# A change to a kernel

A Trainium2 kernel in raw Bass. Each change is traced through the code before it is run; then its result is given, and at the end why.

## The inputs

From the reference program:

~~~python
kernel_name = 'mk_gnn_ffn_d4_gnn_r8_32a928'
~~~

The reference program's inputs, by name, type and shape:

~~~text
x: float32 [256, 768]
src: int32 [4096]
dst: int32 [4096]
edge_type_3: int32 [4096]
L0_gnn_query_embs: float32 [8, 64, 768]
L0_gnn_W_rel1: float32 [3, 768, 768]
L0_gnn_W_root1: float32 [768, 768]
L0_gnn_b1: float32 [768]
L0_gnn_W_rel2: float32 [3, 768, 768]
L0_gnn_W_root2: float32 [768, 768]
L0_gnn_b2: float32 [768]
L0_gnn_Wg: float32 [768, 1536]
L0_gnn_bg: float32 [768]
L0_gnn_Wq: float32 [768, 1536]
L0_gnn_bq: float32 [768]
L0_ffn_g1: float32 [768]
L0_ffn_b1: float32 [768]
L0_ffn_g2: float32 [768]
L0_ffn_b2: float32 [768]
L0_ffn_Wr: float32 [768]
L0_ffn_br: float32 []
L0_ffn_Wq: float32 [768, 768]
L0_ffn_bq: float32 [768]
L0_ffn_Wk: float32 [768, 768]
L0_ffn_bk: float32 [768]
L0_ffn_Wv: float32 [768, 768]
L0_ffn_bv: float32 [768]
L0_ffn_Wo: float32 [768, 768]
L0_ffn_bo: float32 [768]
L0_ffn_Wm: float32 [768, 768]
L0_ffn_bm: float32 [768]
L0_ffn_W1: float32 [768, 384]
L0_ffn_bf1: float32 [384]
L0_ffn_W2: float32 [384, 768]
L0_ffn_bf2: float32 [768]
L1_gnn_W1: float32 [768, 1024]
L1_gnn_a_src1: float32 [4, 256]
L1_gnn_a_dst1: float32 [4, 256]
L1_gnn_b1: float32 [1024]
L1_gnn_g1: float32 [1024]
L1_gnn_be1: float32 [1024]
L1_gnn_Wr1: float32 [768, 1024]
L1_gnn_br1: float32 [1024]
L1_gnn_W2: float32 [1024, 768]
L1_gnn_a_src2: float32 [1, 768]
L1_gnn_a_dst2: float32 [1, 768]
L1_gnn_b2: float32 [768]
L1_gnn_g2: float32 [768]
L1_gnn_be2: float32 [768]
L1_gnn_Wr2: float32 [1024, 768]
L1_gnn_br2: float32 [768]
L1_ffn_Wr: float32 [8, 768]
L1_ffn_Wi: float32 [8, 384, 768]
L1_ffn_bi: float32 [8, 384]
L1_ffn_Wo: float32 [8, 768, 384]
L1_ffn_bo: float32 [8, 768]
L2_gnn_W1: float32 [1024, 768]
L2_gnn_att_src1: float32 [8, 128]
L2_gnn_att_dst1: float32 [8, 128]
L2_gnn_b1: float32 [1024]
L2_gnn_W2: float32 [768, 1024]
L2_gnn_att_src2: float32 [1, 768]
L2_gnn_att_dst2: float32 [1, 768]
L2_gnn_b2: float32 [768]
L2_ffn_gate_w: float32 [8, 768]
L2_ffn_gate_b: float32 [8]
L2_ffn_W1: float32 [8, 768, 768]
L2_ffn_B1: float32 [8, 768]
L2_ffn_W3: float32 [8, 768, 768]
L2_ffn_B3: float32 [8, 768]
L2_ffn_W2: float32 [8, 384, 768]
L2_ffn_B2: float32 [8, 768]
L2_ffn_Ws1: float32 [768, 768]
L2_ffn_Bs1: float32 [768]
L2_ffn_Ws3: float32 [768, 768]
L2_ffn_Bs3: float32 [768]
L2_ffn_Ws2: float32 [384, 768]
L2_ffn_Bs2: float32 [768]
L3_gnn_W: float32 [64, 64]
L3_gnn_attn_l: float32 [1, 12, 64]
L3_gnn_attn_r: float32 [1, 12, 64]
L3_gnn_W_res: float32 [64, 64]
L3_ffn_W_qkv: float32 [2304, 768]
L3_ffn_b_qkv: float32 [2304]
L3_ffn_W_gate: float32 [8, 768]
L3_ffn_b_gate: float32 [8]
L3_ffn_A: float32 [8, 16, 768]
L3_ffn_B_lora: float32 [8, 2304, 16]
L3_ffn_W_proj: float32 [768, 768]
L3_ffn_b_proj: float32 [768]
~~~

## The kernel

This version passes the check below. Parts that the changes do not touch are left out, as marked.

~~~python
from contextlib import ExitStack
import concourse.bass as bass
from concourse import mybir
P = 128
F32 = mybir.dt.float32
BF16 = mybir.dt.bfloat16
I32 = mybir.dt.int32
ALU = mybir.AluOpType
ACT = mybir.ActivationFunctionType
AX = mybir.AxisListType
N = 256
D = 768
KT = 6
NSLOT = 4
SLOT = 4608
NROW = 3
BIG = -1.0e30
NEDGE_T = 32
COLS = {}
MARKS = []
def _cols():
    at = 0
    for name, n in [
        ("g0b1", 6), ("g0b2", 6), ("g0bg", 6), ("g0bq", 6),
        ("f0g1", 6), ("f0b1", 6), ("f0g2", 6), ("f0b2", 6), ("f0Wr", 6), ("f0bq", 6), ("f0bk", 6),
        ("f0bf1", 3), ("f0br", 1),
        ("g1g1", 8), ("g1be1", 8), ("g1br1", 8),
        ("f1bi", 24), ("f1Wr", 48),
        ("f2gw", 48), ("f2gb", 8), ("f2B1", 48), ("f2B3", 48), ("f2Bs1", 6), ("f2Bs3", 6),
        ("g3BD", 256), ("f3bq", 6), ("f3bk", 6), ("f3gw", 48), ("f3gb", 8),
        ("ident", 128), ("iota", 768), ("pidx", 2), ("lt8", 64), ("eps", 1),
    ]:
        COLS[name] = (at, n)
        at += n
    return at
NCOL = _cols()
class Queue:
    def __init__(self, sem):
        self.sem, self.count, self.items = sem, 0, []
    def do(self, fn, *after):
        self.count += 1
        self.items.append((after, fn, self.sem, 1))
        return (self.sem, self.count)
    def quiet(self, fn, *after):
        self.items.append((after, fn, None, 0))
    def dma(self, fn, sem, *after):
        self.items.append((after, fn, sem, 16))
    def emit(self, eng):
        seen = {}
        for after, fn, sem, inc in self.items:
            for s, v in after:
                if seen.get(id(s), 0) < v:
                    eng.wait_ge(s, v)
                    seen[id(s)] = v
            ins = fn(eng)
            if sem is not None:
                ins.then_inc(sem, inc)
class Bank:
    def __init__(self, t):
        self.t, self.free = t, ()
class Slot:
    def __init__(self, ap, sem):
        self.ap, self.sem, self.loads, self.free = ap, sem, 0, ()
def build(nc, dr, out, dbg=None):
    ctx = ExitStack()
    with ctx:
        def sb(name, n, dt=F32):
            return ctx.enter_context(nc.sbuf_tensor(name, [P, n], dt))
        def newsem(name):
            return ctx.enter_context(nc.semaphore(name))
        banks = [Bank(ctx.enter_context(nc.psum_tensor(f"ps{i}", [P, 512], F32))) for i in range(8)]
        ring = [Slot(sb(f"w{i}", SLOT), newsem(f"s_w{i}")) for i in range(NSLOT)]
        rows = [Slot(sb(f"r{i}", 1024), newsem(f"s_r{i}")) for i in range(NROW)]
        X = sb("X", 1536)
        XN = sb("XN", 1536)
        XTt = sb("XT", 1536)
        cp = sb("cp", NCOL)
        Cn = sb("Cn", 512)
        NM = sb("NM", 512)
# ... lines 80 to 82 left out
        SM = sb("SM", 3072)
        WK = sb("WK", 18432)
        s_v, s_s, s_g, s_t = newsem("s_v"), newsem("s_s"), newsem("s_g"), newsem("s_t")
        s_x, s_c, s_e, s_q, s_out, s_dbg = (newsem(n) for n in ("s_x", "s_c", "s_e", "s_q", "s_out", "s_dbg"))
        V, S, G, T, L = Queue(s_v), Queue(s_s), Queue(s_g), Queue(s_t), Queue(None)
        L2 = S
        x3 = X[:, :].rearrange("p (m f) -> p m f", m=2)
        xn3 = XN[:, :].rearrange("p (m f) -> p m f", m=2)
        XT = XTt[:, :].rearrange("p (k n) -> p k n", k=KT)
        AhT = AhTt[:, :].rearrange("p (r k n) -> p r k n", r=3, k=2)
        Cn3, NM3, C13, NM13 = (t[:, :].rearrange("p (m s) -> p m s", m=2) for t in (Cn, NM, C1, NM1))
        def col(name, i=0, n=None):
            a, w = COLS[name]
            return cp[:, a + i:a + i + (w - i if n is None else n)]
        ident = col("ident")
        sm_at = [0]
        def small(n):
            a = sm_at[0]
            sm_at[0] += n
            assert sm_at[0] <= 3072
            return SM[:, a:a + n]
        def wk(_at, **kw):
            n = 1
            for v in kw.values():
                n *= v
            names = list(kw)
            v = WK[:, _at:_at + n]
            if len(names) == 1:
                return v
            return v.rearrange("p (%s) -> p %s" % (" ".join(names), " ".join(names)),
                               **{k: kw[k] for k in names[:-1]})
        turn = [0, 0]
        def load(name, width, index=None):
            s = ring[turn[0] % NSLOT]
            turn[0] += 1
            src = dr[name] if index is None else dr[name][index]
            L.dma(lambda e, s=s, src=src: e.dma_start(s.ap[:, 0:width], src), s.sem, *s.free)
            s.loads += 1
            s.tok = (s.sem, 16 * s.loads)
            return s
        def wv(s, a, kt, n):
            return s.ap[:, a:a + kt * n].rearrange("p (k n) -> p k n", k=kt)
        def load_row(name, width, parts=None):
            s = rows[turn[1] % NROW]
            turn[1] += 1
            if parts is None:
                L.dma(lambda e, s=s: e.dma_start(s.ap[:, 0:width], dr[name].partition_broadcast(P)), s.sem, *s.free)
            else:
                L.dma(lambda e, s=s: e.dma_start(s.ap[0:parts, 0:width], dr[name]), s.sem, *s.free)
            s.loads += 1
            s.tok = (s.sem, 16 * s.loads)
            return s
        bt = [0]
        def bank():
            b = banks[bt[0] % 8]
            bt[0] += 1
            return b
        def mm(b, o, pairs, after, first=True, last=True):
            n = len(pairs)
            tok = None
            for i, (l, r) in enumerate(pairs):
                a = tuple(after) + tuple(b.free) if i == 0 else ()
                fn = lambda e, l=l, r=r, st=(i == 0 and first), sp=(i == n - 1 and last): e.matmul(
                    o, l, r, start=st, stop=sp, skip_group_check=not (first and last))
                if i == n - 1:
                    tok = T.do(fn, *a)
                else:
                    T.quiet(fn, *a)
            return tok
        def tr(b, o, i, after):
            n = i.shape[0]
            return T.do(lambda e: e.transpose(o, i, ident[0:n, 0:n]), *after, *b.free)
        ev = [0]
        def copy(o, i, *after):
            ev[0] += 1
            if ev[0] % 2:
                return S.do(lambda e: e.activation(o, i, ACT.Copy), *after)
            return V.do(lambda e: e.tensor_copy(o, i), *after)
        def act(o, i, f, *after, bias=0.0, scale=1.0, accum=None):
            kw = dict(bias=bias, scale=scale)
            if accum is not None:
                kw["accum_out"] = accum
            return S.do(lambda e: e.activation(o, i, f, **kw), *after)
        def tt(o, a, b, op, *after, q=None):
            return (q or V).do(lambda e: e.tensor_tensor(o, a, b, op), *after)
        def ts(o, a, s1, s2, op0, op1, *after, q=None):
            if op1 is None:
                return (q or V).do(lambda e: e.tensor_scalar(o, a, s1, None, op0), *after)
            return (q or V).do(lambda e: e.tensor_scalar(o, a, s1, s2, op0, op1), *after)
        def stt(o, a, s, b, op0, op1, *after):
            return V.do(lambda e: e.scalar_tensor_tensor(out=o, in0=a, scalar=s, in1=b, op0=op0, op1=op1), *after)
        def red(o, a, op, *after, negate=None):
            if negate:
                return V.do(lambda e: e.tensor_reduce(o, a, AX.X, op, negate=True), *after)
            return V.do(lambda e: e.tensor_reduce(o, a, AX.X, op), *after)
        def ln(src, dst, F, after, dst_free=()):
            half = F // 2
            ag = small(4).rearrange("p (m a) -> p m a", m=2)
            rs = small(2)
            sts = [small(12), small(12)]
            for m in range(2):
                for c in range(2):
                    t = V.do(lambda e, m=m, c=c: e.bn_stats(
                        sts[m][:, 6 * c:6 * c + 6], src[:, m, c * half:(c + 1) * half]), *per_tile(after, m))
                t = V.do(lambda e, m=m: e.bn_aggr(ag[:, m, :], sts[m]), t)
            t = act(rs, ag[:, :, 1], ACT.Sqrt, t, bias=col("eps"))
            t = V.do(lambda e: e.reciprocal(rs, rs), t)
            return [V.do(lambda e, m=m: e.tensor_scalar(
                dst[:, m, 0:F], src[:, m, 0:F], ag[:, m, 0:1], rs[:, m:m + 1], ALU.subtract, ALU.mult), t, *dst_free)
                for m in range(2)]
        def per_tile(after, m):
            return after[m] if isinstance(after, tuple) else after
        def to_T(src, kt, dst, after, evac=None, dst_free=()):
            bs = [bank() for _ in range(kt // 2)]
            for m in range(2):
                for k in range(kt):
                    b, h = bs[k // 2], (k % 2) * 256
                    t = tr(b, b.t[:, h + m * P:h + (m + 1) * P], src[:, m, k * P:(k + 1) * P], per_tile(after, m))
                    if m and k % 2:
                        b.tok = t
            toks = []
            for k in range(0, kt, 2):
                b = bs[k // 2]
                if evac is not None:
                    r = [evac(k + h, b.t[:, h * 256:h * 256 + 256], b.tok) for h in range(2)]
                    b.free = tuple(r)
                    toks += r
                else:
                    t = copy(dst[:, k:k + 2, :], b.t[:, :].rearrange("p (k n) -> p k n", k=2), b.tok, *dst_free)
                    b.free = (t,)
                    toks += [t, t]
            return toks
        def lin_node(lhs, after, w, wtok, n, evac, extra=None):
            toks, t = [], None
            for m in range(2):
                for c0 in range(0, n, 512):
                    c1 = min(n, c0 + 512)
                    b = bank()
                    o = b.t[:, 0:c1 - c0]
                    pairs = [(l[:, m * P:(m + 1) * P], r[:, c0:c1]) for l, r in zip(lhs, w)]
                    if extra is not None:
                        pairs.append(extra(m, c0, c1))
                    t = mm(b, o, pairs, tuple(after) + tuple(wtok))
                    r = evac(m, c0, c1, o, t)
                    b.free = (r,)
                    toks.append(r)
            return toks, t
        def lin_T(w, f, rhs, after, n=256):
            b = bank()
            o = b.t[:, 0:n]
            t = mm(b, o, [(l[:, f * P:(f + 1) * P], r) for l, r in zip(w, rhs)], after)
            return b, o, t
        def pair(lt, *more):
            return ([lt[0], *more], [lt[1], *more])
        def tiles(v, k):
            return [v[:, i, :] for i in range(k)]
        MARKS.append(("adj", len(T.items)))
        S.dma(lambda e: e.dma_start(cp[:, :], dr["cols"]), s_c)
        ctok = (s_c, 16)
        S.dma(lambda e: e.dma_start(x3, dr["x"].rearrange("(m p) f -> p m f", p=P)), s_x)
        ei = wk(16640, a=96).bitcast(I32)
        S.dma(lambda e: e.dma_start(ei, dr["edges"]), s_e)
        qT = wk(0, k=6, n=512)
        S.dma(lambda e: e.dma_start(wk(0, n=3072), dr["queries"]), s_q)
        ef = wk(16736, a=96)
        et = V.do(lambda e: e.tensor_copy(ef, ei), (s_e, 16))
        dcode = wk(16832, a=32)
        et = stt(dcode, ef[:, 64:96], 256.0, ef[:, 32:64], ALU.mult, ALU.add, et)
        NB = 4
        oh = [wk(14592 + 512 * i, a=512).bitcast(BF16) for i in range(NB)]
        acc = [bank() for _ in range(6)]
        ufree = [()] * NB
        iota = col("iota")
        for c in range(NEDGE_T):
            u = oh[c % NB]
            t1 = ts(u[:, 0:256], iota[:, 0:256], ef[:, c:c + 1], None, ALU.is_equal, None, et, ctok, *ufree[c % NB])
            t2 = ts(u[:, 256:1024], iota, dcode[:, c:c + 1], None, ALU.is_equal, None, et, ctok, *ufree[c % NB])
            for j in range(6):
                fn = lambda e, j=j, u=u, c=c: e.matmul(
                    acc[j].t[:, 0:256], u[:, 256 + j * P:256 + (j + 1) * P], u[:, 0:256],
                    start=(c == 0), stop=(c == NEDGE_T - 1))
                if j == 5:
                    t = T.do(fn, t1, t2)
                else:
                    T.quiet(fn, t1, t2)
            ufree[c % NB] = (t,)
        Cr = wk(13056, r=3, m=2, n=256)
        cnt = small(6)
        crt = []
        for j in range(6):
            r, m = divmod(j, 2)
            a = copy(Cr[:, r, m, :], acc[j].t[:, 0:256], t)
            acc[j].free = (a,)
            crt.append(a)
        a = red(cnt, wk(13056, j=6, n=256), ALU.add, *crt)
        a = tt(Cn3, Cr[:, 0, :, :], Cr[:, 1, :, :], ALU.add, *crt)
        ctot = tt(Cn3, Cn3, Cr[:, 2, :, :], ALU.add, a)
        a = ts(cnt, cnt, 1.0, None, ALU.max, None, ctot)
        a = V.do(lambda e: e.reciprocal(cnt, cnt), a)
        Cj = wk(13056, j=6, n=256)
        a = tt(Cj, Cj, cnt.unsqueeze(2).broadcast_to((P, 6, 256)), ALU.mult, a)
        aht = []
        for r in range(3):
            b = bank()
            for k in range(2):
                for m in range(2):
                    t = tr(b, b.t[:, k * 256 + m * P:k * 256 + (m + 1) * P], Cr[:, r, m, k * P:(k + 1) * P], (a,))
            t = copy(AhT[:, r, :, :], b.t[:, :].rearrange("p (k n) -> p k n", k=2), t)
            b.free = (t,)
            aht.append(t)
        nmt = ts(NM[:, :], Cn[:, :], 0.0, BIG, ALU.is_equal, ALU.mult, ctot)
        t = V.do(lambda e: e.tensor_copy(C1[:, :], Cn[:, :]), ctot)
        for m in range(2):
            t = tt(C13[:, m, m * P:(m + 1) * P], C13[:, m, m * P:(m + 1) * P], ident, ALU.add, t, ctok)
        c1t = ts(NM1[:, :], C1[:, :], 0.0, BIG, ALU.is_equal, ALU.mult, t)
        MARKS.append(("L0gnn", len(T.items)))
        lt = ln(x3, xn3, D, [(s_x, 16), ctok])
        xtt = to_T(xn3, KT, XT, pair(lt, ctok))
        qgT = wk(3072, k=6, n=512)
        w = load("Wgq", SLOT)
        wt = tiles(wv(w, 0, 6, 768), 6)
        qgt = []
        for f in range(6):
            b, o, t = lin_T(wt, f, tiles(qT, 6), [w.tok, (s_q, 16)], n=512)
            t2 = act(qgT[:, f, :], o, ACT.Identity, t, ctok, bias=col("g0bg", f, 1))
            b.free = (t2,)
            qgt.append(t2)
        w.free = (t,)
        hT = wk(6144, k=6, n=256)
        hgT = wk(7680, k=6, n=256)
        qiT = wk(9216, k=6, n=256)
        aT = wk(10752, k=6, n=256)
        ahT = wk(12288, r=3, k=6, n=256)
        TB = [wk(12288 + 2048 * i, n=32, l=64) for i in range(3)]
        def rgcn(hN, hNt, hTin, hTt, rel, root, bcol, out_free):
            at = {}
            for r in range(3):
# ... lines 320 to 331 left out
            for i in range(4):
                w = load(root, SLOT) if i == 0 else load(rel, SLOT, i - 1)
                W = wv(w, 0, 6, 768)
                for f in range(6):
                    b, h = bs[f // 2], (f % 2) * 256
                    for k in range(6):
                        rhs = hTin[:, k, :] if i == 0 else ahT[:, i - 1, k, :]
                        aft = []
                        if k == 0:
                            aft = [w.tok] + (list(b.free) + list(hTt) if i == 0 else [])
                        if i > 0 and f == 0:
                            aft.append(at[i - 1, k])
                        fn = lambda e, b=b, h=h, W=W, k=k, f=f, rhs=rhs, st=(i == 0 and k == 0 and f % 2 == 0), \
                            sp=(i == 3 and k == 5): e.matmul(
                            b.t[:, h:h + 256], W[:, k, f * P:(f + 1) * P], rhs, start=st, stop=sp,
                            skip_group_check=True)
                        if k == 5:
                            t = T.do(fn, *aft)
                        else:
                            T.quiet(fn, *aft)
# ... lines 352 to 364 left out
        def gate(ht):
# ... lines 366 to 375 left out
            for f in range(6):
                for bb in range(8):
                    i = tbi[0] % 3
                    tbi[0] += 1
                    B = TB[i]
# ... lines 381 to 404 left out
        ht, _ = rgcn(xn3, lt, XT, xtt, "Wrel1", "Wroot1", "g0b1", [])
# ... lines 406 to 417 left out
        ht, _ = rgcn(xn3, hnt, hT, [r], "Wrel2", "Wroot2", "g0b2", last_red)
# ... lines 419 to 431 left out
        dbg_after = []
        def snapshot(toks):
            if dbg is None:
                return []
            i = ndbg[0]
            ndbg[0] += 1
            L.dma(lambda e: e.dma_start(dbg[i].rearrange("(m p) f -> p m f", p=P), x3), s_dbg, *toks)
            return [(s_dbg, 16 * ndbg[0])]
        xt = list(xt) + snapshot(xt)
        def attention(qTv, kTv, vv, after, E0, ctx_out):
# ... lines 442 to 446 left out
            def scores(h):
# ... lines 448 to 456 left out
                E = Eb[h % 3]
# ... lines 458 to 465 left out
            def turn_p(h):
                b = bank()
                E = Eb[h % 3]
                for k in range(2):
                    for m in range(2):
                        t = tr(b, b.t[:, k * 256 + m * P:k * 256 + (m + 1) * P], E[:, m, k * P:(k + 1) * P],
                               (st[h],))
                efree[h % 3] = (t,)
                t = copy(Pb[h % 3], b.t[:, :].rearrange("p (k n) -> p k n", k=2), t, *pfree[h % 3])
                b.free = (t,)
                st[h] = t
# ... lines 477 to 498 left out
        lt = ln(x3, xn3, D, xt)
        HN = wk(0, m=2, f=768)
# ... lines 501 to 508 left out
        b.free = (srt,)
# ... lines 510 to 514 left out
        b.free = (t,)
# ... lines 516 to 536 left out
        b.free = (mrt,)
# ... lines 538 to 542 left out
        b.free = (mtt,)
# ... lines 544 to 560 left out
        for name, dst, bc in (("f0Wq", qA, "f0bq"), ("f0Wk", kA, "f0bk")):
# ... lines 562 to 568 left out
            w.free = (t,)
        w = load("f0Wv", SLOT)
        rb = load_row("f0bv", 768)
        vt, t = lin_node(tiles(nT, 6), nt, tiles(wv(w, 0, 6, 768), 6), [w.tok], 768,
                         lambda m, c0, c1, p, t: tt(vA[:, m, c0:c1], p, rb.ap[:, c0:c1], ALU.add, t, rb.tok))
        w.free, rb.free = (t,), tuple(vt)
        ctt = attention(qA, kA, vA, [*qk, *vt], 10752, lambda k, p, t: tt(
            ct[:, k, :], p, mrow[:, 0, :], ALU.mult, t, mrt))
        wo, wm = load("f0Wo", SLOT), load("f0Wm", SLOT)
        rb = load_row("f0bom", 768, parts=2)
        hx = wk(0, m=2, f=768)
        ot, t = lin_node(tiles(ct, 6) + tiles(mixT, 6), [*ctt, mixt, rb.tok, mtt],
                         tiles(wv(wo, 0, 6, 768), 6) + tiles(wv(wm, 0, 6, 768), 6), [wo.tok, wm.tok], 768,
                         lambda m, c0, c1, p, t: tt(hx[:, m, c0:c1], p, xn3[:, m, c0:c1], ALU.add, t),
                         extra=lambda m, c0, c1: (mT[0:2, m * P:(m + 1) * P], rb.ap[0:2, c0:c1]))
        wo.free = wm.free = rb.free = (t,)
        lt = ln(hx, xn3, D, ot)
        nt = to_T(xn3, KT, nT, [*lt, t], evac=lambda k, p, t: act(
            nT[:, k, :], p, ACT.Identity, t, bias=col("f0b2", k, 1), scale=col("f0g2", k, 1)))
        w = load("f0W12", SLOT)
        w1 = tiles(wv(w, 0, 6, 384), 6)
        w2 = tiles(wv(w, 2304, 3, 768), 3)
        gT = wk(4608, k=3, n=256)
        gt = []
        for f in range(3):
            b, o, t = lin_T(w1, f, tiles(nT, 6), [w.tok, *nt])
            r = act(gT[:, f, :], o, ACT.Gelu, t, bias=col("f0bf1", f, 1))
            b.free = (r,)
            gt.append(r)
        rb = load_row("f0bf2", 768)
        t = tt(x3, x3, hx, ALU.add, *ot)
        t = tt(x3, x3, rb.ap[:, 0:768].unsqueeze(1).broadcast_to((P, 2, 768)), ALU.add, t, rb.tok)
        rb.free = (t,)
        xt, t = lin_node(tiles(gT, 3), gt, w2, [], 768, lambda m, c0, c1, p, tk, t=t: tt(
            x3[:, m, c0:c1], x3[:, m, c0:c1], p, ALU.add, tk, t))
        w.free = (t,)
        xt = list(xt) + snapshot(xt)
        def head_dots(xl, H, C, row_s, row_d, after, tmp):
            res = []
            t = None
            for row in (row_s, row_d):
                a = small(2 * H).rearrange("p (m h) -> p m h", m=2)
                for m in range(2):
                    x4 = xl[:, m, :].rearrange("p (h c) -> p h c", h=H)
                    r4 = row.ap[:, 0:H * C].rearrange("p (h c) -> p h c", h=H)
                    t4 = tmp[:, 0:H * C].rearrange("p (h c) -> p h c", h=H)
                    t = tt(t4, x4, r4, ALU.mult, *after, row.tok, *([t] if t else []))
                    t = red(a[:, m, :], t4, ALU.add, t)
                row.free = (t,)
                res.append((a, t))
            return res
        def gat(H, C, xl, xlt, row_s, row_d, Cm, NMm, cmt, E0, o_evac, free=()):
            tmp = WK[:, E0:E0 + 3072]
            (asr, ast), (ads, adt) = head_dots(xl, H, C, row_s, row_d, [*xlt, *free], tmp)
            E = [wk(E0 + m * H * 256, h=H, n=256) for m in range(2)]
            PT = [wk(E0 + 2 * H * 256 + 512 * i, k=2, n=256) for i in range(3)]
            et = [None, None]
            for h0 in range(0, H, 2):
                h1 = min(H, h0 + 2)
                b = bank()
                for h in range(h0, h1):
                    for k in range(2):
                        t = tr(b, b.t[:, (h - h0) * 256 + k * P:(h - h0) * 256 + (k + 1) * P],
                               asr[:, k, h:h + 1].broadcast_to((P, P)), (ast, adt))
                pv = b.t[:, 0:(h1 - h0) * 256].rearrange("p (h n) -> p h n", n=256)
                for m in range(2):
                    et[m] = tt(E[m][:, h0:h1, :], pv,
                               ads[:, m, h0:h1].unsqueeze(2).broadcast_to((P, h1 - h0, 256)), ALU.add, t, adt)
                b.free = (et[1],)
            dens = []
            for m in range(2):
                Ef = WK[:, E0 + m * H * 256:E0 + (m + 1) * H * 256]
                t = stt(Ef, Ef, 0.2, Ef, ALU.mult, ALU.max, et[m])
                t = tt(E[m], E[m], NMm[:, m, :].unsqueeze(1).broadcast_to((P, H, 256)), ALU.add, t, *cmt)
                mx, den = small(H), small(H)
                t = red(mx, E[m], ALU.max, t)
                t = tt(E[m], E[m], mx.unsqueeze(2).broadcast_to((P, H, 256)), ALU.subtract, t)
                t = act(Ef, Ef, ACT.Exp, t)
                t = tt(E[m], E[m], Cm[:, m, :].unsqueeze(1).broadcast_to((P, H, 256)), ALU.mult, t)
                et[m] = t
                t = red(den, E[m], ALU.add, t)
                t = ts(den, den, 1e-16, None, ALU.add, None, t)
                t = V.do(lambda e, den=den: e.reciprocal(den, den), t)
                dens.append((den, t))
            pfree = [()] * 3
            pt = {}
            per = max(1, min(4, 512 // C))
            toks = []
            hold = {}
            def turn_p(h):
                b = bank()
                for k in range(2):
                    for m in range(2):
                        t = tr(b, b.t[:, k * 256 + m * P:k * 256 + (m + 1) * P], E[m][:, h, k * P:(k + 1) * P],
                               (et[m],))
                t = copy(PT[h % 3], b.t[:, :].rearrange("p (k n) -> p k n", k=2), t, *pfree[h % 3])
                b.free = (t,)
                pt[h] = t
            def agg(h):
                Pt = PT[h % 3]
                for m in range(2):
                    for c0 in range(0, C, 512):
                        c1 = min(C, c0 + 512)
                        j = h % per
                        if j == 0:
                            hold[m] = bank()
                        b = hold[m]
                        t = mm(b, b.t[:, j * C:j * C + c1 - c0],
                               [(Pt[:, k, m * P:(m + 1) * P], xl[:, k, h * C + c0:h * C + c1]) for k in range(2)],
                               [pt[h], *xlt])
                        if j == per - 1 or h == H - 1:
                            den, dt = dens[m]
                            r = o_evac(m, h - j, h + 1, c0, c1, b.t[:, 0:j * C + c1 - c0], den, (t, dt))
                            b.free = (r,)
                            toks.append(r)
                pfree[h % 3] = (t,)
            for h in range(H + 1):
                if h < H:
                    turn_p(h)
                if h >= 1:
                    agg(h - 1)
            return toks, t
        def scale_evac(dst, C):
            def f(m, h0, h1, c0, c1, p, den, toks):
                if c1 - c0 < C:
                    return V.do(lambda e: e.tensor_scalar(dst[:, m, c0:c1], p, den[:, h0:h0 + 1], None, ALU.mult),
                                *toks)
                n = h1 - h0
                return tt(dst[:, m, h0 * C:h1 * C].rearrange("p (h c) -> p h c", h=n),
                          p.rearrange("p (h c) -> p h c", h=n),
                          den[:, h0:h1].unsqueeze(2).broadcast_to((P, n, C)), ALU.mult, *toks)
            return f
        def bcast2(row, n):
            return row.ap[:, 0:n].unsqueeze(1).broadcast_to((P, 2, n))
        MARKS.append(("L1gnn", len(T.items)))
        lt = ln(x3, xn3, D, xt)
        xtt = to_T(xn3, KT, XT, pair(lt))
        xl = wk(0, m=2, f=1024)
        xlt = []
        for c in range(2):
            w = load("g1W1", 3072, c)
            a, t = lin_node(tiles(XT, 6), xtt, tiles(wv(w, 0, 6, 512), 6), [w.tok], 512,
                            lambda m, c0, c1, p, t, c=c: copy(xl[:, m, c * 512:(c + 1) * 512], p, t))
            w.free = (t,)
            xlt += a
        rT = wk(2048, k=8, n=256)
        rt = []
        for c in range(2):
            w = load("g1Wr1", 3072, c)
            wt = tiles(wv(w, 0, 6, 512), 6)
            for f in range(4):
                b, o, t = lin_T(wt, f, tiles(XT, 6), [w.tok, *xtt])
                r = act(rT[:, c * 4 + f, :], o, ACT.Identity, t, bias=col("g1br1", c * 4 + f, 1))
                b.free = (r,)
                rt.append(r)
            w.free = (t,)
        rs, rd = load_row("g1as1", 1024), load_row("g1ad1", 1024)
        o1 = wk(4096, m=2, f=1024)
        ot, t = gat(4, 256, xl, xlt, rs, rd, C13, NM13, [c1t], 6144, scale_evac(o1, 256))
        rb = load_row("g1b1", 1024)
        t = tt(o1, o1, bcast2(rb, 1024), ALU.add, *ot, rb.tok)
        rb.free = (t,)
        lt = ln(o1, o1, 1024, [t])
        h1T = wk(0, k=8, n=256)
        nt = to_T(o1, 8, h1T, lt, evac=lambda k, p, t: act(
            h1T[:, k, :], p, ACT.Relu, t, *ot, bias=col("g1be1", k, 1), scale=col("g1g1", k, 1)))
        h1t = tt(h1T, h1T, rT, ALU.add, *nt, *rt)
        xl = wk(2048, m=2, f=768)
        ws = [load("g1W2", 3072, c) for c in range(2)]
        wt = [x for w in ws for x in tiles(wv(w, 0, 4, 768), 4)]
        xlt, t = lin_node(tiles(h1T, 8), [h1t], wt, [w.tok for w in ws], 768,
                          lambda m, c0, c1, p, t: copy(xl[:, m, c0:c1], p, t))
        for w in ws:
            w.free = (t,)
        ws = [load("g1Wr2", 3072, c) for c in range(2)]
        wt = [x for w in ws for x in tiles(wv(w, 0, 4, 768), 4)]
        rb = load_row("g1br2", 768)
        r2t, t = lin_node(tiles(h1T, 8), [h1t], wt, [w.tok for w in ws], 768,
                          lambda m, c0, c1, p, t: tt(x3[:, m, c0:c1], x3[:, m, c0:c1], p, ALU.add, t, *ot))
        for w in ws:
            w.free = (t,)
        r2t = tt(x3, x3, bcast2(rb, 768), ALU.add, *r2t, rb.tok)
        rb.free = (r2t,)
        rs, rd = load_row("g1as2", 768), load_row("g1ad2", 768)
        o1 = wk(3584, m=2, f=768)
        ot, t = gat(1, 768, xl, xlt, rs, rd, C13, NM13, [c1t], 6144, scale_evac(o1, 768))
        rb = load_row("g1b2", 768)
        t = tt(o1, o1, bcast2(rb, 768), ALU.add, *ot, rb.tok)
        rb.free = (t,)
        lt = ln(o1, o1, 768, [t])
        rb = load_row("g1g2", 768)
        t = tt(o1, o1, bcast2(rb, 768), ALU.mult, *lt, rb.tok)
        rb.free = (t,)
        rb = load_row("g1be2", 768)
        t = tt(o1, o1, bcast2(rb, 768), ALU.add, t, rb.tok)
        rb.free = (t,)
        t = tt(x3, x3, o1, ALU.add, t, r2t)
        xt = [t] + snapshot([t])
        lt8 = col("lt8").rearrange("p (e j) -> p e j", e=8)
        def top2(val, n, t):
            g = small(2 * n * n).rearrange("p (m e j) -> p m e j", m=2, e=n)
            q = small(2 * n * n).rearrange("p (m e j) -> p m e j", m=2, e=n)
            sel = small(2 * n).rearrange("p (m e) -> p m e", m=2)
            for m in range(2):
                vj = val[:, m, :].unsqueeze(1).broadcast_to((P, n, n))
                ve = val[:, m, :].unsqueeze(2).broadcast_to((P, n, n))
                a = tt(q[:, m, :, :], vj, ve, ALU.is_equal, t)
                a = tt(q[:, m, :, :], q[:, m, :, :], lt8[:, 0:n, 0:n], ALU.mult, a)
                b = tt(g[:, m, :, :], vj, ve, ALU.is_gt, t)
                b = tt(g[:, m, :, :], g[:, m, :, :], q[:, m, :, :], ALU.add, a, b)
                b = red(sel[:, m, :], g[:, m, :, :], ALU.add, b)
            return sel, ts(sel, sel, 2.0, None, ALU.is_lt, None, b)
        def gate_logits(wname, xT, xtt):
            b = bank()
            wvw = col(wname).rearrange("p (k e) -> p k e", k=6)
            for m in range(2):
                t = mm(b, b.t[:, 8 * m:8 * m + 8],
                       [(xT[:, k, m * P:(m + 1) * P], wvw[:, k, :]) for k in range(6)], xtt)
            return b, b.t[:, 0:16].rearrange("p (m e) -> p m e", m=2), t
        def softmax8(z, t):
            mx, sm = small(2), small(2)
            t = red(mx, z, ALU.max, t)
            t = tt(z, z, mx.unsqueeze(2).broadcast_to((P, 2, 8)), ALU.subtract, t)
            t = act(z, z, ACT.Exp, t)
            return sm, t
        def norm8(z, w, sm, t):
            t = red(sm, w, ALU.add, t)
            t = V.do(lambda e: e.reciprocal(sm, sm), t)
            return tt(z, z, sm.unsqueeze(2).broadcast_to((P, 2, 8)), ALU.mult, t)
        def comb_T(comb, n, t, at):
            b = bank()
            for m in range(2):
                t2 = mm(b, b.t[0:n, m * P:(m + 1) * P], [(comb[:, m, :], ident)], [t])
            o = wk(at, n=256)
            r = V.do(lambda e: e.tensor_copy(o[0:n, :], b.t[0:n, 0:256]), t2)
            b.free = (r,)
            return o, r
        MARKS.append(("L1ffn", len(T.items)))
        lt = ln(x3, xn3, D, xt)
        xtt = to_T(xn3, KT, XT, pair(lt))
# ... lines 809 to 811 left out
        b.free = (t,)
# ... lines 813 to 818 left out
        rb = load_row("f1bo", 768, parts=8)
# ... lines 820 to 826 left out
        rb.free = (t,)
# ... lines 828 to 830 left out
        def down(w, w2, gv, gt, comb, e, gi):
            idx = [0]
            def evac(m, c0, c1, p, t):
                i = idx[0]
                idx[0] += 1
                xv = x3[:, m, c0:c1]
                xt[i] = stt(xv, p, comb[:, m, e:e + 1], xv, ALU.mult, ALU.add, t, xt[i], cbt) if comb is not None \
                    else tt(xv, xv, p, ALU.add, t, xt[i])
                return xt[i]
            _, t = lin_node(tiles(gv, 3), gt, w2, [w.tok], 768, evac)
            gfree[gi] = (t,)
            w.free = (t,)
# ... lines 843 to 859 left out
        lt = ln(x3, xn3, D, xt)
        xtt = to_T(xn3, KT, XT, pair(lt))
        xl = wk(0, m=2, f=1024)
        xlt = []
# ... lines 864 to 869 left out
        rs, rd = load_row("g2as1", 1024), load_row("g2ad1", 1024)
        o1 = wk(2048, m=2, f=1024)
        ot, t = gat(8, 128, xl, xlt, rs, rd, Cn3, NM3, [nmt], 6144, scale_evac(o1, 128))
        rb = load_row("g2b1", 1024)
        t = tt(o1, o1, bcast2(rb, 1024), ALU.add, *ot, rb.tok)
        rb.free = (t,)
        h1T = wk(4096, k=8, n=256)
        nt = to_T(o1, 8, h1T, [t], evac=lambda k, p, t: act(h1T[:, k, :], p, ACT.Relu, t))
        xl = wk(0, m=2, f=768)
        ws = [load("g2W2", 3072, c) for c in range(2)]
        wt = [x for w in ws for x in tiles(wv(w, 0, 4, 768), 4)]
        xlt, t = lin_node(tiles(h1T, 8), nt, wt, [w.tok for w in ws], 768,
                          lambda m, c0, c1, p, t: copy(xl[:, m, c0:c1], p, t, *ot))
        for w in ws:
            w.free = (t,)
        rs, rd = load_row("g2as2", 768), load_row("g2ad2", 768)
        o1 = wk(2048, m=2, f=768)
        ot, t = gat(1, 768, xl, xlt, rs, rd, Cn3, NM3, [nmt], 6144, scale_evac(o1, 768))
        rb = load_row("g2b2", 768)
        t = tt(o1, o1, bcast2(rb, 768), ALU.add, *ot, rb.tok)
        rb.free = (t,)
# ... lines 891 to 893 left out
        lt = ln(x3, xn3, D, xt)
        xtt = to_T(xn3, KT, XT, pair(lt))
# ... lines 896 to 898 left out
        b.free = (t,)
# ... lines 900 to 915 left out
        rb = load_row("f2B2", 768, parts=9)
# ... lines 917 to 923 left out
        rb.free = (t,)
# ... lines 925 to 930 left out
        for e in range(9):
# ... lines 932 to 938 left out
            H = hb[i]
# ... lines 940 to 968 left out
        lt = ln(x3, xn3, D, xt)
        xtt = to_T(xn3, KT, XT, pair(lt))
        ft = wk(0, m=2, f=768)
        res = wk(1536, m=2, f=768)
        BD = col("g3BD")
# ... lines 974 to 991 left out
        rs, rd = load_row("g3al", 768), load_row("g3ar", 768)
        o1 = wk(3072, m=2, f=768)
        ot, t = gat(12, 64, ft, ftt, rs, rd, Cn3, NM3, [nmt], 4608, scale_evac(o1, 64))
# ... lines 995 to 999 left out
        lt = ln(x3, xn3, D, xt)
        xtt = to_T(xn3, KT, XT, pair(lt))
# ... lines 1002 to 1004 left out
        b.free = (t,)
# ... lines 1006 to 1013 left out
        adt = []
# ... lines 1015 to 1027 left out
        b.free = (adTt,)
        LB = wl.ap[:, 768:3072]
# ... lines 1030 to 1042 left out
        rb = load_row("f3bv", 768)
# ... lines 1044 to 1046 left out
        w.free, wl.free, rb.free = (t,), (t,), tuple(vt)
# ... lines 1048 to 1050 left out
        rb = load_row("f3bp", 768)
# ... lines 1052 to 1055 left out
        L.dma(lambda e: e.dma_start(out.rearrange("(m p) f -> p m f", p=P), x3), s_out, *xt)
        L.quiet(lambda e: e.wait_ge(s_out, 16))
        if dbg is not None:
            L.quiet(lambda e: e.wait_ge(s_dbg, 16 * ndbg[0]))
        MARKS.append(("end", len(T.items)))
        block = ctx.enter_context(nc.Block())
        @block.sync
        def _(e):
            L.emit(e)
        @block.scalar
        def _(e):
            S.emit(e)
        @block.vector
        def _(e):
            V.emit(e)
        @block.gpsimd
        def _(e):
            G.emit(e)
        @block.tensor
        def _(e):
            T.emit(e)
def _lay(i):
    import numpy as np
    def W(w):
        k, n = w.shape
        return w.reshape(k // P, P, n).transpose(1, 0, 2).reshape(P, -1)
    def C(v):
        return np.asarray(v).reshape(-1, P).T
    def wide(v):
        v = np.asarray(v).reshape(-1)
        return np.broadcast_to(v, (P, v.size))
# ... lines 1087 to 1115 left out
    def eo(w):
        return np.concatenate([w[..., ::2], w[..., 1::2]], -1)
# ... lines 1118 to 1129 left out
    BD = np.zeros((P, 256), np.float32)
# ... lines 1131 to 1153 left out
DEBUG = False
def kernel(**inputs):
    import concourse.bacc as _bacc
    from concourse.bass_utils import run_bass_kernel_spmd as _run
    nc = _bacc.Bacc("TRN2", target_bir_lowering=False, num_devices=1)
    arrays = _lay(inputs)
    dr = {k: nc.dram_tensor(k + "_in", v.shape, mybir.dt.from_np(v.dtype), kind="ExternalInput").ap()
          for k, v in arrays.items()}
    out = nc.dram_tensor("out", (N, D), F32, kind="ExternalOutput").ap()
    dbg = nc.dram_tensor("dbg", (8, N, D), F32, kind="ExternalOutput").ap() if DEBUG else None
    build(nc, dr, out, dbg)
    r = _run(nc, [{k + "_in": v for k, v in arrays.items()}], core_ids=[0])
    return r.results[0]["out"]
~~~

## The check

Each version is built for the chip and then run in the instruction-level simulator with its race detector on. The run must end, and the outputs must be finite and agree with the reference within bounds. A version can fail by a data race, a semaphore race, a deadlock, NaN or inf, wrong values, a read of memory that it has not written, or a refusal by the build. The simulator fills memory that was never written with NaN and refuses most reads of bytes that still belong to an earlier tile.

## Change 1, to the kernel above

~~~diff
--- before.py
+++ after.py
@@ -5,6 +5,7 @@
 F32 = mybir.dt.float32
 BF16 = mybir.dt.bfloat16
 I32 = mybir.dt.int32
+I16 = mybir.dt.int16
 ALU = mybir.AluOpType
 ACT = mybir.ActivationFunctionType
 AX = mybir.AxisListType
@@ -140,8 +141,10 @@
         def mm(b, o, pairs, after, first=True, last=True):
             n = len(pairs)
             tok = None
-            for i, (l, r) in enumerate(pairs):
+            for i, pr_ in enumerate(pairs):
+                l, r = pr_[0], pr_[1]
                 a = tuple(after) + tuple(b.free) if i == 0 else ()
+                a += tuple(pr_[2:])
                 fn = lambda e, l=l, r=r, st=(i == 0 and first), sp=(i == n - 1 and last): e.matmul(
                     o, l, r, start=st, stop=sp, skip_group_check=not (first and last))
                 if i == n - 1:
@@ -237,13 +240,15 @@
         def tiles(v, k):
             return [v[:, i, :] for i in range(k)]
         MARKS.append(("adj", len(T.items)))
-        S.dma(lambda e: e.dma_start(cp[:, :], dr["cols"]), s_c)
+        ei = wk(16640, a=96).bitcast(I32)
+        L.dma(lambda e: e.dma_start(ei, dr["edges"]), s_e)
+        L.dma(lambda e: e.dma_start(x3, dr["x"].rearrange("(m p) f -> p m f", p=P)), s_x)
+        L.dma(lambda e: e.dma_start(cp[:, :], dr["cols"]), s_c)
         ctok = (s_c, 16)
-        S.dma(lambda e: e.dma_start(x3, dr["x"].rearrange("(m p) f -> p m f", p=P)), s_x)
-        ei = wk(16640, a=96).bitcast(I32)
-        S.dma(lambda e: e.dma_start(ei, dr["edges"]), s_e)
         qT = wk(0, k=6, n=512)
-        S.dma(lambda e: e.dma_start(wk(0, n=3072), dr["queries"]), s_q)
+        L.dma(lambda e: e.dma_start(wk(0, n=3072), dr["queries"]), s_q)
+        lt = ln(x3, xn3, D, [(s_x, 16), ctok])
+        xtt = to_T(xn3, KT, XT, pair(lt, ctok))
         ef = wk(16736, a=96)
         et = V.do(lambda e: e.tensor_copy(ef, ei), (s_e, 16))
         dcode = wk(16832, a=32)
@@ -253,18 +258,21 @@
         acc = [bank() for _ in range(6)]
         ufree = [()] * NB
         iota = col("iota")
+        io16 = wk(16896, a=384).bitcast(I16)
+        iot = V.do(lambda e: e.tensor_copy(io16, iota), ctok)
         for c in range(NEDGE_T):
             u = oh[c % NB]
-            t1 = ts(u[:, 0:256], iota[:, 0:256], ef[:, c:c + 1], None, ALU.is_equal, None, et, ctok, *ufree[c % NB])
-            t2 = ts(u[:, 256:1024], iota, dcode[:, c:c + 1], None, ALU.is_equal, None, et, ctok, *ufree[c % NB])
+            t1 = ts(u[:, 0:256], io16[:, 0:256], ef[:, c:c + 1], None, ALU.is_equal, None, et, iot, *ufree[c % NB])
+            t2 = ts(u[:, 256:1024], io16, dcode[:, c:c + 1], None, ALU.is_equal, None, et, iot, *ufree[c % NB])
             for j in range(6):
                 fn = lambda e, j=j, u=u, c=c: e.matmul(
                     acc[j].t[:, 0:256], u[:, 256 + j * P:256 + (j + 1) * P], u[:, 0:256],
                     start=(c == 0), stop=(c == NEDGE_T - 1))
+                fr = acc[j].free if c == 0 else ()
                 if j == 5:
-                    t = T.do(fn, t1, t2)
+                    t = T.do(fn, t1, t2, *fr)
                 else:
-                    T.quiet(fn, t1, t2)
+                    T.quiet(fn, t1, t2, *fr)
             ufree[c % NB] = (t,)
         Cr = wk(13056, r=3, m=2, n=256)
         cnt = small(6)
@@ -274,6 +282,16 @@
             a = copy(Cr[:, r, m, :], acc[j].t[:, 0:256], t)
             acc[j].free = (a,)
             crt.append(a)
+        qgT = wk(3072, k=6, n=512)
+        w = load("Wgq", SLOT)
+        wt = tiles(wv(w, 0, 6, 768), 6)
+        qgt = []
+        for f in range(6):
+            b, o, t = lin_T(wt, f, tiles(qT, 6), [w.tok, (s_q, 16)], n=512)
+            t2 = act(qgT[:, f, :], o, ACT.Identity, t, ctok, bias=col("g0bg", f, 1))
+            b.free = (t2,)
+            qgt.append(t2)
+        w.free = (t,)
         a = red(cnt, wk(13056, j=6, n=256), ALU.add, *crt)
         a = tt(Cn3, Cr[:, 0, :, :], Cr[:, 1, :, :], ALU.add, *crt)
         ctot = tt(Cn3, Cn3, Cr[:, 2, :, :], ALU.add, a)
@@ -296,18 +314,6 @@
             t = tt(C13[:, m, m * P:(m + 1) * P], C13[:, m, m * P:(m + 1) * P], ident, ALU.add, t, ctok)
         c1t = ts(NM1[:, :], C1[:, :], 0.0, BIG, ALU.is_equal, ALU.mult, t)
         MARKS.append(("L0gnn", len(T.items)))
-        lt = ln(x3, xn3, D, [(s_x, 16), ctok])
-        xtt = to_T(xn3, KT, XT, pair(lt, ctok))
-        qgT = wk(3072, k=6, n=512)
-        w = load("Wgq", SLOT)
-        wt = tiles(wv(w, 0, 6, 768), 6)
-        qgt = []
-        for f in range(6):
-            b, o, t = lin_T(wt, f, tiles(qT, 6), [w.tok, (s_q, 16)], n=512)
-            t2 = act(qgT[:, f, :], o, ACT.Identity, t, ctok, bias=col("g0bg", f, 1))
-            b.free = (t2,)
-            qgt.append(t2)
-        w.free = (t,)
         hT = wk(6144, k=6, n=256)
         hgT = wk(7680, k=6, n=256)
         qiT = wk(9216, k=6, n=256)
@@ -603,12 +609,20 @@
             x3[:, m, c0:c1], x3[:, m, c0:c1], p, ALU.add, tk, t))
         w.free = (t,)
         xt = list(xt) + snapshot(xt)
+        def ttr(o, a, b, op0, op1, init, acc, *after):
+            return V.do(lambda e: e.tensor_tensor_reduce(o, a, b, 1.0, init, op0, op1, acc), *after)
         def head_dots(xl, H, C, row_s, row_d, after, tmp):
             res = []
             t = None
             for row in (row_s, row_d):
                 a = small(2 * H).rearrange("p (m h) -> p m h", m=2)
                 for m in range(2):
+                    if H <= 8:
+                        for h in range(H):
+                            t = ttr(tmp[:, h * C:(h + 1) * C], xl[:, m, h * C:(h + 1) * C],
+                                    row.ap[:, h * C:(h + 1) * C], ALU.mult, ALU.add, 0.0, a[:, m, h:h + 1],
+                                    *after, row.tok, *([t] if t else []))
+                        continue
                     x4 = xl[:, m, :].rearrange("p (h c) -> p h c", h=H)
                     r4 = row.ap[:, 0:H * C].rearrange("p (h c) -> p h c", h=H)
                     t4 = tmp[:, 0:H * C].rearrange("p (h c) -> p h c", h=H)
@@ -617,12 +631,13 @@
                 row.free = (t,)
                 res.append((a, t))
             return res
-        def gat(H, C, xl, xlt, row_s, row_d, Cm, NMm, cmt, E0, o_evac, free=()):
+        def gat(H, C, xl, xlt, row_s, row_d, Cm, NMm, cmt, E0, o_evac, free=(), during=None):
             tmp = WK[:, E0:E0 + 3072]
             (asr, ast), (ads, adt) = head_dots(xl, H, C, row_s, row_d, [*xlt, *free], tmp)
-            E = [wk(E0 + m * H * 256, h=H, n=256) for m in range(2)]
+            E = wk(E0, m=2, h=H, n=256)
             PT = [wk(E0 + 2 * H * 256 + 512 * i, k=2, n=256) for i in range(3)]
-            et = [None, None]
+            F = [wk(E0 + 2 * H * 256 + 1536 + 512 * i, m=2, n=256) for i in range(3)]
+            mx = small(2 * H).rearrange("p (m h) -> p m h", m=2)
             for h0 in range(0, H, 2):
                 h1 = min(H, h0 + 2)
                 b = bank()
@@ -630,46 +645,52 @@
                     for k in range(2):
                         t = tr(b, b.t[:, (h - h0) * 256 + k * P:(h - h0) * 256 + (k + 1) * P],
                                asr[:, k, h:h + 1].broadcast_to((P, P)), (ast, adt))
-                pv = b.t[:, 0:(h1 - h0) * 256].rearrange("p (h n) -> p h n", n=256)
-                for m in range(2):
-                    et[m] = tt(E[m][:, h0:h1, :], pv,
-                               ads[:, m, h0:h1].unsqueeze(2).broadcast_to((P, h1 - h0, 256)), ALU.add, t, adt)
-                b.free = (et[1],)
-            dens = []
-            for m in range(2):
-                Ef = WK[:, E0 + m * H * 256:E0 + (m + 1) * H * 256]
-                t = stt(Ef, Ef, 0.2, Ef, ALU.mult, ALU.max, et[m])
-                t = tt(E[m], E[m], NMm[:, m, :].unsqueeze(1).broadcast_to((P, H, 256)), ALU.add, t, *cmt)
-                mx, den = small(H), small(H)
-                t = red(mx, E[m], ALU.max, t)
-                t = tt(E[m], E[m], mx.unsqueeze(2).broadcast_to((P, H, 256)), ALU.subtract, t)
-                t = act(Ef, Ef, ACT.Exp, t)
-                t = tt(E[m], E[m], Cm[:, m, :].unsqueeze(1).broadcast_to((P, H, 256)), ALU.mult, t)
-                et[m] = t
-                t = red(den, E[m], ALU.add, t)
-                t = ts(den, den, 1e-16, None, ALU.add, None, t)
-                t = V.do(lambda e, den=den: e.reciprocal(den, den), t)
-                dens.append((den, t))
-            pfree = [()] * 3
-            pt = {}
+                for h in range(h0, h1):
+                    for m in range(2):
+                        r = ttr(E[:, m, h, :], b.t[:, (h - h0) * 256:(h - h0 + 1) * 256], NMm[:, m, :], ALU.add,
+                                ALU.max, 3.0 * BIG, mx[:, m, h:h + 1], t, *cmt)
+                b.free = (r,)
+            if during is not None:
+                during()
+            b1, b2, den = (small(2 * H).rearrange("p (m h) -> p m h", m=2) for _ in range(3))
+            t = tt(mx, mx, ads, ALU.add, r)
+            t = stt(mx, mx, 0.2, mx, ALU.mult, ALU.max, t)
+            t2 = stt(b2, ads, 0.2, mx, ALU.mult, ALU.subtract, t)
+            t1 = tt(b1, ads, mx, ALU.subtract, t)
+            ffree, pfree = [()] * 3, [()] * 3
+            pt, et = {}, {}
             per = max(1, min(4, 512 // C))
             toks = []
             hold = {}
+            def soft(h):
+                Fh = F[h % 3]
+                for m in range(2):
+                    act(Fh[:, m, :], E[:, m, h, :], ACT.Exp, t1, t2, r, *ffree[h % 3], bias=b1[:, m, h:h + 1])
+                    a = act(E[:, m, h, :], E[:, m, h, :], ACT.Exp, bias=b2[:, m, h:h + 1], scale=0.2)
+                a = tt(E[:, :, h, :], E[:, :, h, :], Fh, ALU.max, a)
+                ffree[h % 3] = (a,)
+                for m in range(2):
+                    et[h] = ttr(E[:, m, h, :], E[:, m, h, :], Cm[:, m, :], ALU.mult, ALU.add, 0.0,
+                                den[:, m, h:h + 1], a)
             def turn_p(h):
                 b = bank()
                 for k in range(2):
                     for m in range(2):
-                        t = tr(b, b.t[:, k * 256 + m * P:k * 256 + (m + 1) * P], E[m][:, h, k * P:(k + 1) * P],
-                               (et[m],))
+                        t = tr(b, b.t[:, k * 256 + m * P:k * 256 + (m + 1) * P], E[:, m, h, k * P:(k + 1) * P],
+                               (et[h],))
                 t = copy(PT[h % 3], b.t[:, :].rearrange("p (k n) -> p k n", k=2), t, *pfree[h % 3])
                 b.free = (t,)
                 pt[h] = t
             def agg(h):
                 Pt = PT[h % 3]
+                j = h % per
+                if j == per - 1 or h == H - 1:
+                    dv = den[:, :, h - j:h + 1]
+                    dt = ts(dv, dv, 1e-16, None, ALU.add, None, et[h])
+                    dt = V.do(lambda e: e.reciprocal(dv, dv), dt)
                 for m in range(2):
                     for c0 in range(0, C, 512):
                         c1 = min(C, c0 + 512)
-                        j = h % per
                         if j == 0:
                             hold[m] = bank()
                         b = hold[m]
@@ -677,16 +698,17 @@
                                [(Pt[:, k, m * P:(m + 1) * P], xl[:, k, h * C + c0:h * C + c1]) for k in range(2)],
                                [pt[h], *xlt])
                         if j == per - 1 or h == H - 1:
-                            den, dt = dens[m]
-                            r = o_evac(m, h - j, h + 1, c0, c1, b.t[:, 0:j * C + c1 - c0], den, (t, dt))
-                            b.free = (r,)
-                            toks.append(r)
+                            q = o_evac(m, h - j, h + 1, c0, c1, b.t[:, 0:j * C + c1 - c0], den[:, m, :], (t, dt))
+                            b.free = (q,)
+                            toks.append(q)
                 pfree[h % 3] = (t,)
-            for h in range(H + 1):
+            for h in range(H + 2):
                 if h < H:
-                    turn_p(h)
-                if h >= 1:
-                    agg(h - 1)
+                    soft(h)
+                if 1 <= h < H + 1:
+                    turn_p(h - 1)
+                if h >= 2:
+                    agg(h - 2)
             return toks, t
         def scale_evac(dst, C):
             def f(m, h0, h1, c0, c1, p, den, toks):
@@ -713,18 +735,20 @@
             xlt += a
         rT = wk(2048, k=8, n=256)
         rt = []
-        for c in range(2):
-            w = load("g1Wr1", 3072, c)
-            wt = tiles(wv(w, 0, 6, 512), 6)
-            for f in range(4):
-                b, o, t = lin_T(wt, f, tiles(XT, 6), [w.tok, *xtt])
-                r = act(rT[:, c * 4 + f, :], o, ACT.Identity, t, bias=col("g1br1", c * 4 + f, 1))
-                b.free = (r,)
-                rt.append(r)
-            w.free = (t,)
+        def skip1():
+            for c in range(2):
+                w = load("g1Wr1", 3072, c)
+                wt = tiles(wv(w, 0, 6, 512), 6)
+                for f in range(4):
+                    b, o, t = lin_T(wt, f, tiles(XT, 6), [w.tok, *xtt])
+                    r = act(rT[:, c * 4 + f, :], o, ACT.Identity, t, bias=col("g1br1", c * 4 + f, 1))
+                    b.free = (r,)
+                    rt.append(r)
+                w.free = (t,)
         rs, rd = load_row("g1as1", 1024), load_row("g1ad1", 1024)
         o1 = wk(4096, m=2, f=1024)
-        ot, t = gat(4, 256, xl, xlt, rs, rd, C13, NM13, [c1t], 6144, scale_evac(o1, 256))
+        ot, t = gat(4, 256, xl, xlt, rs, rd, C13, NM13, [c1t], 6144, scale_evac(o1, 256),
+                    during=skip1)
         rb = load_row("g1b1", 1024)
         t = tt(o1, o1, bcast2(rb, 1024), ALU.add, *ot, rb.tok)
         rb.free = (t,)
@@ -740,18 +764,22 @@
                           lambda m, c0, c1, p, t: copy(xl[:, m, c0:c1], p, t))
         for w in ws:
             w.free = (t,)
-        ws = [load("g1Wr2", 3072, c) for c in range(2)]
-        wt = [x for w in ws for x in tiles(wv(w, 0, 4, 768), 4)]
-        rb = load_row("g1br2", 768)
-        r2t, t = lin_node(tiles(h1T, 8), [h1t], wt, [w.tok for w in ws], 768,
-                          lambda m, c0, c1, p, t: tt(x3[:, m, c0:c1], x3[:, m, c0:c1], p, ALU.add, t, *ot))
-        for w in ws:
-            w.free = (t,)
-        r2t = tt(x3, x3, bcast2(rb, 768), ALU.add, *r2t, rb.tok)
-        rb.free = (r2t,)
+        r2 = []
+        def skip2():
+            ws = [load("g1Wr2", 3072, c) for c in range(2)]
+            wt = [x for w in ws for x in tiles(wv(w, 0, 4, 768), 4)]
+            rb = load_row("g1br2", 768)
+            r2t, t = lin_node(tiles(h1T, 8), [h1t], wt, [w.tok for w in ws], 768,
+                              lambda m, c0, c1, p, t: tt(x3[:, m, c0:c1], x3[:, m, c0:c1], p, ALU.add, t, *lt))
+            for w in ws:
+                w.free = (t,)
+            r2t = tt(x3, x3, bcast2(rb, 768), ALU.add, *r2t, rb.tok)
+            rb.free = (r2t,)
+            r2.append(r2t)
         rs, rd = load_row("g1as2", 768), load_row("g1ad2", 768)
         o1 = wk(3584, m=2, f=768)
-        ot, t = gat(1, 768, xl, xlt, rs, rd, C13, NM13, [c1t], 6144, scale_evac(o1, 768))
+        ot, t = gat(1, 768, xl, xlt, rs, rd, C13, NM13, [c1t], 6144, scale_evac(o1, 768),
+                    during=skip2)
         rb = load_row("g1b2", 768)
         t = tt(o1, o1, bcast2(rb, 768), ALU.add, *ot, rb.tok)
         rb.free = (t,)
@@ -762,7 +790,7 @@
         rb = load_row("g1be2", 768)
         t = tt(o1, o1, bcast2(rb, 768), ALU.add, t, rb.tok)
         rb.free = (t,)
-        t = tt(x3, x3, o1, ALU.add, t, r2t)
+        t = tt(x3, x3, o1, ALU.add, t, *r2)
         xt = [t] + snapshot([t])
         lt8 = col("lt8").rearrange("p (e j) -> p e j", e=8)
         def top2(val, n, t):
~~~

### Trace

1. The hunks in order.
- `I16` is added. `mm` unpacks `pr_[0], pr_[1]` and appends `pr_[2:]` to the waits.
- The four input DMAs move from `S` to `L`, with edges first. `ln` and `to_T` of layer 0 move ahead of the adjacency (XN, XT, banks).
- `io16` at WK 16896 replaces `iota` in the one-hot compares. The adjacency matmuls take `fr` at `c == 0`.
- The `qgT` block moves to just after the `Cr` copies.
- `ttr` is new, and `head_dots` uses it for `H <= 8`.
- `gat` is rewritten: one E tile, three F buffers, `mx`, `b1`, `b2`, `den`, `soft`, a three-stage head loop, and `during`.
- `skip1` and `skip2` wrap the two residual projections. `r2` carries the result to the last add.

2. `mm`. All visible pairs hold two items, and the left-out callers went through the old two-name unpacking. `pr_[2:]` is therefore `()`, and `a` is a tuple in both branches. Nothing changes.

3. DMA move. Each of s_e, s_x, s_c and s_q still gets one increment of 16 and is waited at 16. Readers: `ef` waits `(s_e, 16)`, `bn_stats` waits `(s_x, 16)` and `ctok`, the `qgT` matmuls wait `(s_q, 16)`, and the transposes wait `ctok` through `pair(lt, ctok)`. No load is read unwaited.

4. Banks at the start. `to_T` with kt=6 takes banks 0, 1, 2, whose `free` becomes the XT copy tokens. `acc` then takes 3, 4, 5, 6, 7, 0. Does acc[5] overwrite bank 0 before the XT copy reads it? At c=0 `fr = acc[j].free` is passed for j=5 through `T.do(fn, t1, t2, *fr)`. For j=0..4 the banks are fresh. At c=17 and c=31 `fr` is empty, but T has already waited. Then `qgT` takes 1..6: banks 1 and 2 carry XT copy tokens, 3..6 carry `acc[j].free = (a,)`, and `mm` adds `b.free`. The three `aht` banks are 7, 0, 1, waited in `tr`. All reuse is ordered.

5. Names carried across. `lt` and `xtt` are set before the adjacency, which assigns neither. The `qgT` loop overwrites `t` after the `crt` copies consumed it; the next line is `a = red(cnt, ..., *crt)`. `aht`, C1 and NM1 assign their own `t`. `qT` is loaded at 0..3072, `qgT` sits at 3072..6144, and Cr starts at 13056, so they are disjoint.

6. `io16`. 384 fp32 words hold 768 int16, at 16896..17280 in a WK of 18432. `dcode` ends at 16864. The writer is V's `tensor_copy`, waiting `ctok`; the readers wait `iot`. Values 0..767 are exact in int16, and VectorE converts integers to fp32 exactly below 2^24 as the Trainium skill's VectorE page states, so the compare is unchanged. TB[2] spans 16384..18432 and overlaps `io16`. Its writers are partly left out, but gate follows rgcn, whose aggregation needs `aht`, which follows every one-hot matmul and hence every `io16` read.

7. `ttr` operands. `tensor_tensor_reduce(o, a, b, 1.0, init, op0, op1, acc)` reads one PSUM tensor at most: `b.t[...]` with `NMm` in SBUF. The skill's PSUM page allows one PSUM input to a VectorE instruction. The outputs are SBUF fp32 and the accumulators are [P,1] slices. Nothing printed contradicts the argument order, though no skill page lists it.

8. `head_dots`, H=4, C=256. h=0 writes tmp 0..256, h=3 writes 768..1024, and each waits the previous `t`. `a[:, m, h:h+1]` covers all eight columns before the transposes wait `(ast, adt)`. H=1 writes 0..768. H=12 keeps the old path. The tmp overlap with E is closed because the E writes wait `t`, a transpose after `adt`.

9. `gat` space. E takes 2·H·256, PT 1536 and F 1536. H=8: 6144+4096+3072 = 13312. H=12: 4608+6144+3072 = 13824. H=4 ends at 11264, H=1 at 9728. All are below 18432. Named live tiles lie under E0: xl, rT, o1 or h1T below 6144, and in the last layer o1 at 3072..4608. Older tenants of the F range had their reads finished before the x3 that `ln` consumed, or, for the second `gat` call of layers 1 and 2, before the first call's `ot`.
SM grows by 4H per call, over 4+1+8+1+12 = 26 heads, so by 104 columns; the total cannot be formed because other calls are left out.

10. The mathematics. E holds as+NM and `mx` its row maximum, then leaky(mx+ads). Leaky relu is monotone, so this is the true maximum. `b1 = ads - mx`, `b2 = 0.2*ads - mx`; the max of exp(E+b1) and exp(0.2E+b2) is exp(leaky(E+ads)-mx). Masked entries near -1e30 give exp 0.
Does a fully masked row break it? There 0.2·E+b2 cancels near 2e29; with a fused multiply-add, the rounding residue could be large, about 1e21, and exp could overflow before the multiply by zero. C13 adds the identity, so layer 1 never has such a row. Layers 2 and 3 use Cn, with 32·128 = 4096 edge slots over 256 nodes, about 16 per node if the edges are spread evenly. An empty row is possible only for unusual inputs, which the lines do not show.

11. `soft`. The first act waits `t1, t2, r`. V tokens count in order, so `r` covers every E and mx write of the score `ttr` calls. Act two overwrites E in place after act one read it with no wait: is that a race? `a` from m=1 covers m=0. The max waits `a`, and both `ttr` calls wait the max. `turn_p` waits `et[h]`.

12. F and PT rotation. h=0,1,2 use F[0..2]; h=3 waits `ffree[0]`, the V max of h=0. PT[(h-1)%3] is rewritten at trip h=4 (turn_p(3)), after agg(0) at trip 2 set `pfree[0]`. With H=4 the trips are 0..5: soft at 0..3, turn_p at 1..4, agg at 2..5. All heads are served. For H=1: soft at 0, turn_p at 1, agg at 2.

13. Aggregation banks. H=12, C=64, per=4: hold takes two banks at agg(0), and three turn_p banks follow before agg(3) closes the group; no eight-bank wrap meets an open group. A later `start` in a held bank clears bits only for finished column groups, so their data stays. `dt` waits `et[h]`, covering den h-j..h. The evacuation result is renamed `q`, so `soft` keeps the outer `r`. `dv` is local to each agg call, so the reciprocal lambda binds correctly.

14. `skip1`. It runs within gat before `*rt` is read. rT at 2048..4096 overlaps neither xl nor o1. The XT reads precede later transposes on T. The score banks are released by `b.free = (r,)`. The S acts wait on T, which waits on V scores and on loads; none waits on `soft`, so no cycle arises.

15. `skip2`. Rows run as2, ad2, br2 in three slots; br2 takes g1b1's slot, whose `free` is set. Wr2 takes the Wr1 ring slots, released on T. The x3 adds wait matmuls that need only h1T, weights and bank releases. h1T 0..2048 is not overwritten during gat: o1 is 3584..5120 and E starts at 6144. `lt` resolves at call time to the norm of o1, before its reassignment. The last add takes `*r2`, set by then.

16. Weighing. No certain fault appears. Remaining doubts are the SM total, the builder's acceptance of `tensor_tensor_reduce`, the unwaited overwrite of step 11, and the empty-row corner of step 10. The riskiest new access is acc[5] in bank 0 against the pending XT copy, closed by `fr = acc[j].free if c == 0 else ()`. The forecast is a pass.

Verdict before the run: it passes the check (chance of passing: 80 in 100).

### Result

The version passed the check.

## Why change 1 passed

A near version failed with a data race:

~~~text
PsumBankConflict: PSUM bank conflict (core 0): PE WRITE(ps0) and the earlier Activation READ(ps0) both use PSUM bank 0, partitions 0-31, and nothing orders them: the earlier instruction is Activation instruction #2 and engine PE is only synchronized with Activation instructions through #1.
Prior Instruction I-240 : ACT Activation wait:S[s_t]>=8 out=[dt.float32@XT_set:[[1536, 128], [1, 512]]] in=[dt.float32@ps0_set:[[512, 128], [1, 512]], 0, 1, 0] func=ActivationFunctionType.Copy  update:S[s_s]++1
[cut]
~~~

From that version to this one:

~~~diff
--- before.py
+++ after.py
@@ -269,8 +269,9 @@
                     acc[j].t[:, 0:256], u[:, 256 + j * P:256 + (j + 1) * P], u[:, 0:256],
                     start=(c == 0), stop=(c == NEDGE_T - 1))
+                fr = acc[j].free if c == 0 else ()
                 if j == 5:
-                    t = T.do(fn, t1, t2)
+                    t = T.do(fn, t1, t2, *fr)
                 else:
-                    T.quiet(fn, t1, t2)
+                    T.quiet(fn, t1, t2, *fr)
             ufree[c % NB] = (t,)
         Cr = wk(13056, r=3, m=2, n=256)
~~~

Moving `ln` and `to_T` ahead of the adjacency is where this could most easily have broken. `to_T` with `kt=6` takes banks 0, 1 and 2, so `acc` takes 3, 4, 5, 6, 7 and then 0 again. The first adjacency matmul of `acc[5]` therefore writes ps0, which the XT copy may still be reading.

The one-hot tokens `t1` and `t2` come from the Vector queue and say nothing of that copy. `fr = acc[j].free if c == 0 else ()`, passed to `T.do(fn, t1, t2, *fr)` at j=5, supplies the missing wait. Banks 3 to 7 are fresh.

The near version lacks `fr`. Its message names the pair: a PE write to ps0 and Activation #2, a Copy from ps0 into `XT_set` waiting `s_t` >= 8. Eight is the eighth transpose (m=1, k=1), the last into bank 0. Activation #1 is the Sqrt of `ln`, which explains "only synchronized with Activation instructions through #1".

The deciding rule is in the message and in the Trainium skill's PSUM page: two engines on one bank and quadrant need ordering. In the kernel before the change `acc` took the first six banks unused, and `to_T` came later, with `*b.free` in `tr`.

On a chip. No chip run of this version is shown, and a pass in the simulator leaves that open.

The trace in hindsight. Step 4 decided it: it wrapped the bank counter, found `acc[5]` in bank 0 against the XT copy, and closed that with `fr`. Step 16 rightly named it the riskiest access; the near run confirms it.

One reason in step 13 does not hold: `agg` is a function of its own, so an `r` assigned in it would be local, and `soft` would keep the outer `r` without the rename to `q`; the conclusion stands. The recounts hold: 26 heads give 104 more SM columns, and the `gat` ends are 13312, 13824, 11264 and 9728.

The result settles that the build accepts `tensor_tensor_reduce`, that SM fits, and that the fully masked row of step 10 causes no failure on these inputs; other inputs are not run.

Step 6 rested partly on left-out `rgcn` and `gate` lines for the reuse of `io16`, and step 2 on left-out callers of `mm`.

To carry over. When a block using rotating PSUM banks is moved ahead of code that takes banks without waiting on `free`, recount the bank numbers past the wrap and check that the first matmul into each reused bank waits for that bank's last reader.
